# A change to a kernel

A Trainium2 kernel in raw Bass. Each change is traced through the code before it is run; then its result is given, and at the end why.

## The inputs

The reference program's inputs, by name, type and shape:

~~~text
x: float32 [32, 128, 128]
cond_1024: float32 [32, 128]
L0_cond_W: float32 [128, 256]
L0_cond_b: float32 [128]
L0_cond_alpha: float32 [128]
L0_attn_Wq: float32 [128, 128]
L0_attn_bq: float32 [128]
L0_attn_Wk: float32 [128, 128]
L0_attn_bk: float32 [128]
L0_attn_Wv: float32 [128, 128]
L0_attn_bv: float32 [128]
L0_attn_Wo: float32 [128, 128]
L0_attn_bo: float32 [128]
L0_attn_rel_k_emb: float32 [257, 8]
L0_attn_rel_v_emb: float32 [257, 8]
L0_cond2_Wx: float32 [128, 128]
L0_cond2_Wh: float32 [128, 128]
L0_cond2_b: float32 [128]
L0_ffn_router_w: float32 [8, 128]
L0_ffn_expert_w1: float32 [8, 512, 128]
L0_ffn_expert_b1: float32 [8, 512]
L0_ffn_expert_w2: float32 [8, 128, 512]
L0_ffn_expert_b2: float32 [8, 128]
~~~

## The kernel

This version passes the check below. Parts that the changes do not touch are left out, as marked.

~~~python
from contextlib import ExitStack
import concourse.bass as bass
from concourse import mybir
F32 = mybir.dt.float32
BF16 = mybir.dt.bfloat16
F16 = mybir.dt.float16
U32 = mybir.dt.uint32
I32 = mybir.dt.int32
ALU = mybir.AluOpType
ACT = mybir.ActivationFunctionType
AX = mybir.AxisListType
P = 128
B = 32
T = 128
D = 128
H = 16
DH = D // H
QUAD = 4
NHG = H // QUAD
BANK = 512
# ... lines 21 to 23 left out
TC = BANK // B
NCH = T // TC
JT = BANK // P
GB = 8
NG = B // GB
# ... lines 29 to 35 left out
NP = 3
KS = NP * NP * DH
def build(nc, a):
    with ExitStack() as ctx:
        def sb(name, shape, dt=F32):
            return ctx.enter_context(nc.sbuf_tensor(name, shape, dt))
        def sem(name):
            return ctx.enter_context(nc.semaphore(name))
        s2_dram = nc.dram_tensor("s2_scratch", (H * B, T, T), F32).ap()
        w2_dram = nc.dram_tensor("w2_scratch", (T * DH, H * B), F32).ap()
        qtb_dram = nc.dram_tensor("qtb_scratch", (NCH, NP, DH * H, BANK), BF16).ap()
        qbt_dram = nc.dram_tensor("qbt_scratch", (NP, DH * H, B * T), BF16).ap()
        kbt_dram = nc.dram_tensor("kbt_scratch", (NP, DH * H, B * T), BF16).ap()
        rk_dram = nc.dram_tensor("rk_scratch", (NP, NP, DH, REL), BF16).ap()
        ident = sb("ident", [P, P])
# ... lines 51 to 62 left out
        VW = NP * (DH + 1)
        V27 = sba("V27", [P, B, H, NP, DH + 1], BF16)
        relv27 = sba("relv27", [P, T, NP, DH + 1], BF16)
# ... lines 66 to 71 left out
        rk = sbs("rk", [DH, REL])
        rkp = sbs("rkp", [DH, NP, REL], BF16)
        relkS = sbs("relkS", [KS, REL], BF16)
        relv = sbs("relv", [P, T, DH])
        qf = sbs("qf", [P, B, TC])
        kf = sbs("kf", [P, B, TC])
        qp = [sbs(f"qp{i}", [P, NP, BANK], BF16) for i in range(2)]
        qfull = sbs("qfull", [P, NP, B, T], BF16)
        kfull = sbs("kfull", [P, NP, B, T], BF16)
        QS2 = [sbs(f"QS2_{i}", [KS, H, BANK], BF16) for i in range(2)]
        SETS = TC // 4
        stage = [sbs(f"s2stage{i}", [P, NHG, 4, T]) for i in range(SETS)]
        vf = [relv[:, i * 4 * H:(i + 1) * 4 * H, :] for i in range(2)] + [sbs("vf2", [P, 4 * H, DH])[:]]
        ps = [ctx.enter_context(nc.psum_tensor(f"bank{i}", [P, BANK], F32)) for i in range(8)]
# ... lines 86 to 127 left out
        def v_part(g, n):
            return V27[:, 4 * g:4 * g + 4].rearrange("p b h n d -> p (b h) n d")[:, :, n, 0:DH]
        def macros(eng, step):
            step(0, 0, True, False, False)
            step(0, 1, True, True, False)
            with eng.Fori(1, NCH // 2) as i:
# ... lines 134 to 137 left out
        with nc.Block() as block:
            @block.sync
            def _(sp):
# ... lines 141 to 148 left out
                win = bass.AP(a["relv"].tensor, 0, [[DH, P], [1, T * DH]])
                sp.dma_start(relv[:].rearrange("p q d -> p (q d)"), win).then_inc(s_rel_in, 16)
                for dst, src in ((wq[:], a["wq"]), (wk[:], a["wk"]), (wv[:], a["wv"]), (wo[:], a["wo"]),
                                 (wx2[:], a["wx2"]), (wh2[:], a["wh2"]),
                                 (ident[:], a["ident"]), (bv_bc[:], a["bv"].partition_broadcast(P))):
# ... lines 154 to 164 left out
                def step(i, r, scan_on, proj_on, rel_on):
# ... lines 166 to 170 left out
                    if proj_on:
# ... lines 172 to 182 left out
                        for n in range(NP):
                            sp.dma_start(QS2[o][n * NP * DH:(n + 1) * NP * DH], qtb_dram[bass.ds(m - 1, 1)].rearrange(
                                "c i (d h) x -> (c i d) h x", h=H)).then_inc(s_qs[o], 16)
# ... lines 186 to 248 left out
            def _(act):
# ... lines 250 to 254 left out
                def step(i, r, scan_on, proj_on, rel_on):
                    m = i * 2 + r
                    for j in range(TC):
                        if scan_on:
# ... lines 259 to 262 left out
                            act.activation(hs[:, bass.ds(t + 1, 1), :], pre[:, :, 1].unsqueeze(1), ACT.Tanh)\
# ... lines 264 to 275 left out
                    if proj_on and not scan_on:
                        act.wait_ge(s_rel, REL_LINKS)
                        for s in range(VG + 1):
                            if s < VG:
                                act.wait_ge(s_vf, s + 1)
                                act.activation(v_part(s, 0), vf[s % 3], ACT.Copy).then_inc(s_v0, 1)
                            if s >= 1:
                                act.wait_ge(s_vrest, s)
                                act.activation(v_part(s - 1, 1), vf[(s - 1) % 3], ACT.Copy).then_inc(s_v1p, 1)
# ... lines 285 to 290 left out
            def _(dve):
# ... lines 292 to 296 left out
                def step(i, r, scan_on, proj_on, rel_on):
                    m = i * 2 + r
                    if proj_on and not scan_on:
                        dve.wait_ge(s_rel, REL_LINKS)
                        for s in range(VG + 2):
                            if s < VG:
                                dve.wait_ge(s_vps, s + 1)
                                dve.tensor_tensor(vf[s % 3].rearrange("p (b h) d -> p b (h d)", b=4),
                                                  ps[s % 2][:].rearrange("p (b e) -> p b e", b=4),
                                                  bv_bc[:].unsqueeze(1).broadcast_to([P, 4, D]), ALU.add)\
                                    .then_inc(s_vf, 1)
                            if 1 <= s <= VG:
                                g = s - 1
                                dve.wait_ge(s_v0, g + 1)
                                dve.tensor_tensor(vf[g % 3], vf[g % 3], v_part(g, 0), ALU.subtract)\
                                    .then_inc(s_vrest, 1)
                            if s >= 2:
                                g = s - 2
                                dve.wait_ge(s_v1p, g + 1)
                                dve.tensor_tensor(v_part(g, 2), vf[g % 3], v_part(g, 1), ALU.subtract)\
                                    .then_inc(s_vp, 1)
                                dve.wait_ge(s_vp, g + 1)
                    for j in range(TC):
                        if scan_on:
                            t = m * TC + j
                            dve.wait_ge(s_h, t + 1)
                            if j == 0:
                                dve.tensor_scalar(x0[:, :, :, 1], xT[:, bass.ds(t, TC), :], 1.0, None, ALU.mult)\
                                    .then_inc(s_x0, 1)
                                dve.wait_ge(s_x0, m + 1)
                            dve.tensor_scalar(gl[:, :, 1].unsqueeze(1), hs[:, bass.ds(t, 1), :], leak[:, 0:1], None,
                                              ALU.mult).then_inc(s_leaked, 1)
                            dve.wait_ge(s_leaked, t + 1)
                            dve.wait_ge(s_gate, t + 1)
                            dve.tensor_tensor_scan(pre[:].rearrange("p b x -> p (b x)"),
                                                   x0[:, j].rearrange("p b x -> p (b x)"),
                                                   gl[:].rearrange("p b x -> p (b x)"), 0.0, ALU.mult, ALU.add)\
                                .then_inc(s_pre, 1)
                        if rel_on:
                            c = m - 2
                            dve.wait_ge(s_s2, c * TC + j + 2)
                            if j % 4 == 0:
                                dve.wait_ge(s_s2w[j // 4], c * 16 + 16)
                            dve.tensor_copy(stage[j // 4][:, :, j % 4, :],
                                            ps[4 + j % 4][:].rearrange("p (g k) -> p g k", k=T)).then_inc(s_s2c, 1)
                macros(dve, step)
            @block.gpsimd
            def _(pool):
                pool.sem_inc(s_qp, 1)
                pool.sem_inc(s_kp, 1)
                def split(parts, rest, link, last):
                    link(pool.tensor_copy(parts[0], rest))
                    link(pool.tensor_tensor(rest, rest, parts[0], ALU.subtract))
                    link(pool.tensor_copy(parts[1], rest))
                    last(pool.tensor_tensor(parts[2], rest, parts[1], ALU.subtract))
                n_rel = [0]
                def rel_link(op):
                    n_rel[0] += 1
                    op.then_inc(s_rel, 1)
                    pool.wait_ge(s_rel, n_rel[0])
                pool.wait_ge(s_rel_in, 32)
                split([rkp[:, n, :] for n in range(NP)], rk[:], rel_link, lambda op: op.then_inc(s_rkp, 1))
                for t9 in (V27[:].rearrange("p b h n d -> p (b h) n d"), relv27[:]):
                    pool.memset(t9[:, :, 0, DH:], 1.0)
                    rel_link(pool.memset(t9[:, :, 1:, DH:], 0.0))
                split([relv27[:, :, n, 0:DH] for n in range(NP)], relv[:], rel_link, rel_link)
                assert n_rel[0] == REL_LINKS
                def step(i, r, scan_on, proj_on, rel_on):
                    if not proj_on:
                        return
                    m = i * 2 + r
                    o = 1 - r
                    fill = i if r else i - 1
                    ts = bass.ds((m - 1) * TC, TC)
                    n = [0]
                    def link(op):
                        n[0] += 1
                        op.then_inc(s_pc, 1)
                        pool.wait_ge(s_pc, (m - 1) * PLINKS + n[0])
                        pool.sem_inc(s_pass, 1)
                    pool.wait_ge(s_qf, m + 1)
                    pool.wait_ge(s_qw[o], fill * 16 + 16)
                    pool.sem_inc(s_pass, 1)
                    split([qp[o][:, x, :] for x in range(NP)], qf[:].rearrange("p b t -> p (b t)"), link,
                          lambda op: op.then_inc(s_qp, 1))
                    pool.wait_ge(s_qp, m + 1)
                    pool.sem_inc(s_pass, 1)
                    link(pool.tensor_copy(qfull[:, :, :, ts], qp[o][:].rearrange("p i (b t) -> p i b t", t=TC)))
                    pool.wait_ge(s_kf, m + 1)
                    pool.sem_inc(s_pass, 1)
                    split([kfull[:, x, :, ts] for x in range(NP)], kf[:], link, lambda op: op.then_inc(s_kp, 1))
                    assert n[0] == PLINKS
                macros(pool, step)
        scan.close()
        with ExitStack() as st4:
            def sb4(name, shape, dt=F32):
                return st4.enter_context(nc.sbuf_tensor(name, shape, dt))
            HH = H // 2
            NU = 2 * GB
            RING = 4
            LEAD = 3
            PAIRS = GB // 2
# ... lines 399 to 418 stand in the diff
            s_add = sem("scores_summed")
            s_max = sem("row_maxima_ready")
            s_sub = sem("maxima_subtracted")
# ... lines 422 to 428 stand in the diff
            s_w1t = sem("value_product_transposed")
            s_w1c = sem("value_product_stored")
            s_w2 = sem("relative_value_product_ready")
            s_v2 = sem("relative_value_product_chain")
            s_w2n = sem("relative_value_product_normalised")
            s_w2t = sem("relative_value_product_transposed")
            s_w2c = sem("relative_value_product_copied")
            s_w2d = [sem(f"relative_value_product_written{i}") for i in range(2)]
            s2_in = s2_dram.rearrange("(h p r) q k -> q h p r k", h=H, r=2)
            PRIME = 2 * 4
            with nc.Block() as block:
                @block.sync
                def _(sp):
                    def load_stacks(g, p):
                        at = bass.ds((g * PAIRS + p) * (2 * T), 2 * T)
                        for j in range(NP):
                            rows = slice(j * NP * DH, (j + 1) * NP * DH)
                            sp.dma_start(QS[p % 2][rows], qbt_dram[:, :, at].rearrange("i (d h) x -> (i d) h x", h=H))\
                              .then_inc(s_qks[p % 2], 16)
                            key = kbt_dram[j:j + 1, :, at].rearrange("j (d h) x -> j d h x", h=H)
                            sp.dma_start(KSt[p % 2][rows], key.broadcast_to([NP, DH, H, 2 * T]))\
                              .then_inc(s_qks[p % 2], 16)
                    with sp.Fori(0, 2) as gp:
                        with sp.Fori(0, 2) as gm:
                            g = gp * 2 + gm
                            for u in range(NU):
                                if u % 4 == 0:
                                    sp.wait_ge(s_s1, g * NU + (u - 4 + PRIME))
                                    sp.sem_inc(s_spass, 1)
                                    load_stacks(g, u // 4)
                                sp.wait_ge(s_add, g * NU + u + 1)
                                sp.sem_inc(s_spass, 1)
                                half = u % 2
                                src = s2_in[:, bass.ds(gm * GB + u // 2, 1), half * HH:(half + 1) * HH,
                                            bass.ds(gp, 1), :]
                                sp.dma_start(s2t[u % RING][:], src.rearrange("q a p r k -> q (a p r) k"))\
# ... lines 465 to 476 stand in the diff
                    pe.sem_inc(s_tr, 2 * RING)
                    pe.sem_inc(s_w2, 1)
                    def content_scores(g, u):
                        bl, half = u // 2, u % 2
                        if u % 4 == 0:
                            p = bl // 2
                            pe.wait_ge(s_qks[p % 2], (g * (PAIRS // 2) + p // 2 + 1) * (32 * NP))
                        pe.wait_ge(s_add, g * NU + u - 1 + RING)
                        x = slice(bl % 2 * T, (bl % 2 + 1) * T)
                        for h in range(HH):
                            mm = pe.matmul(ps[2 * (u % 2) + h // 4][:, h % 4 * T:(h % 4 + 1) * T],
                                           QS[bl // 2 % 2][:, half * HH + h, x],
                                           KSt[bl // 2 % 2][:, half * HH + h, x], start=True, stop=True)
                        mm.then_inc(s_s1, 1)
                    def group(g, last):
                        for s in range(NU + 2):
                            if s < NU - LEAD:
                                content_scores(g, s + LEAD)
                            elif s < NU and not last:
                                content_scores(g + 1, s + LEAD - NU)
                            if s < NU:
                                pe.wait_ge(s_exp, g * NU + s + 1)
# ... lines 499 to 513 stand in the diff
                                        mm = pe.matmul(ps[6][:, h * VW:(h + 1) * VW], part[:, bl * H + h, :],
                                                       V27[:, bass.ds(g * GB + bl, 1), h].rearrange(
                                                           "p b n d -> p (b n d)"),
                                                       start=(part is PTh), stop=(part is PTl))
                                mm.then_inc(s_w1, 1)
                            if s >= 3 and s % 2:
                                bl = (s - 3) // 2
                                pe.wait_ge(s_w1n, g * GB + bl + 2)
# ... lines 522 to 528 stand in the diff
                                if c == 0:
                                    pe.wait_ge(s_w1c, g * GB + GB + 1)
                                elif c >= 2:
                                    pe.wait_ge(s_w2n, g * NQC + c)
                                for j in range(QC):
                                    q = QC * c + j
                                    for part in (PTh, PTl):
                                        mm = pe.matmul(ps[7 - c % 2][:, j * VW:(j + 1) * VW], part[:, :, q],
                                                       relv27[:, T - 1 - q].rearrange("p n d -> p (n d)"),
                                                       start=(part is PTh), stop=(part is PTl))
                                mm.then_inc(s_w2, 1)
                            if c >= 2:
                                n = c - 2
# ... lines 542 to 548 stand in the diff
                    with pe.Fori(0, NG - 1) as g:
                        group(g, last=False)
                    group(NG - 1, last=True)
                @block.vector
                def _(dve):
                    dve.sem_inc(s_add, RING)
                    dve.sem_inc(s_w1n, 1)
                    dve.sem_inc(s_ptl, 1)
                    dve.sem_inc(s_w2n, 1)
                    def normalise(s_chain, links, bank, n, summed, rec, out, ready):
                        parts = ps[bank][:, 0:n * VW].rearrange("p (n x d) -> p n d x", x=NP, d=DH + 1)
                        dve.tensor_reduce(summed[:], parts, AX.X, ALU.add).then_inc(s_chain, 1)
                        dve.wait_ge(s_chain, links + 1)
                        dve.reciprocal(rec[:].unsqueeze(2), summed[:, :, DH:]).then_inc(s_chain, 1)
                        dve.wait_ge(s_chain, links + 2)
                        dve.tensor_tensor(out[:], summed[:, :, 0:DH], rec[:].unsqueeze(2).broadcast_to([P, n, DH]),
                                          ALU.mult).then_inc(ready, 1)
                    def scores(g, u):
                        r = u % RING
                        dve.wait_ge(s_s1, g * NU + u + 1 + PRIME)
                        dve.wait_ge(s_s2l[r], (g * (NU // RING) + u // RING + 1) * 16)
                        dve.wait_ge(s_tr, (g * NU + u + 1) * 2)
                        for x in range(2):
                            op = dve.tensor_tensor(sc[r][:, 4 * x:4 * x + 4, :],
                                                   ps[2 * (u % 2) + x][:].rearrange("p (h k) -> p h k", k=T),
                                                   s2t[r][:, 4 * x:4 * x + 4, :], ALU.add)
                        op.then_inc(s_add, 1)
                        dve.wait_ge(s_add, g * NU + u + 1 + RING)
                        dve.tensor_reduce(mx[r][:], sc[r][:], AX.X, ALU.max).then_inc(s_max, 1)
                    def group(g, last):
                        for s in range(NU + 1):
                            if s < NU - LEAD:
# ... lines 581 to 593 stand in the diff
                                bl = (s - 2) // 2
# ... lines 595 to 606 stand in the diff
                        group(g, last=False)
                    group(NG - 1, last=True)
                @block.scalar
                def _(act):
                    act.sem_inc(s_w2c, 1)
                    act.sem_inc(s_w1c, 1)
                    for r in range(2):
                        act.sem_inc(s_w2d[r], 16)
                    act.preload_act_table_set("exp_and_others")
                    def numerators(g, u):
                        act.wait_ge(s_sub, g * NU + u + 1)
                        act.activation(sc[u % RING][:], sc[u % RING][:], ACT.Exp, scale=DH ** -0.5).then_inc(s_exp, 1)
                    def group(g, last):
                        for s in range(NU + 2):
                            for x in range(2):
                                if s >= NU:
                                    break
                                act.wait_ge(s_tr, (g * NU + s + RING) * 2 + x + 1)
                                if s == 0 and x == 0:
                                    act.wait_ge(s_w2, g * NQC + 1)
# ... lines 627 to 632 stand in the diff
                                numerators(g + 1, s + LEAD - 1 - NU)
                            if s >= 3 and s % 2:
                                bl = (s - 3) // 2
                                act.wait_ge(s_w1t, g * GB + bl + 1)
                                act.activation(OT1[:, bass.ds(g * GB + bl, 1), :], ps[7][:, 0:T].unsqueeze(1), ACT.Copy)\
                                   .then_inc(s_w1c, 1)
                        for n in range(NQC):
                            act.wait_ge(s_w2t, g * NQC + n + 1)
                            act.wait_ge(s_w2d[n % 2], (g * (NQC // 2) + n // 2) * 16 + 16)
                            act.activation(w2s[n % 2][:], ps[4 + n % 2][:, 0:P], ACT.Copy).then_inc(s_w2c, 1)
                            act.wait_ge(s_w2c, g * NQC + n + 2)
                            act.dma_start(w2_dram[n * P:(n + 1) * P, bass.ds(g * P, P)], w2s[n % 2][:])\
                               .then_inc(s_w2d[n % 2], 16)
                    for u in range(LEAD - 1):
                        numerators(0, u)
                    with act.Fori(0, NG - 1) as g:
                        group(g, last=False)
                    group(NG - 1, last=True)
                    for r in range(2):
                        act.wait_ge(s_w2d[r], 16 * NG * (NQC // 2) + 16)
        att.close()
        x1r = sb("x1r", [P, NT, D])
        with ExitStack() as st5:
            OT2 = st5.enter_context(nc.sbuf_tensor("OT2", [P, T, B], F32))
            s_ot2 = sem("relative_value_outputs_loaded")
            s_y = sem("output_projection_ready")
            s_x1 = sem("residual_ready")
            s_x1t = sem("residual_transposed")
            s_x1r = sem("residual_rows_ready")
            with nc.Block() as block:
                w2_in = w2_dram.rearrange("(q d) (h b) -> h d q b", d=DH, b=B)
                @block.sync
                def _(sp):
                    for h in range(0, H, 2):
                        sp.dma_start(OT2[h * DH:(h + 1) * DH, :, :], w2_in[h]).then_inc(s_ot2, 16)
                @block.scalar
                def _(act):
                    for h in range(1, H, 2):
                        act.dma_start(OT2[h * DH:(h + 1) * DH, :, :], w2_in[h]).then_inc(s_ot2, 16)
                    for c in range(NCH):
                        act.wait_ge(s_x1t, c + 1)
                        act.activation(x1r[:, c * JT:(c + 1) * JT, :], ps[2 + c % 2][:].rearrange("p (j d) -> p j d", d=D),
                                       ACT.Copy).then_inc(s_x1r, 1)
                @block.tensor
                def _(pe):
                    pe.wait_ge(s_ot2, 16 * H)
                    for c in range(NCH + 1):
                        if c < NCH:
                            ts = slice(c * TC, (c + 1) * TC)
                            if c >= 2:
                                pe.wait_ge(s_x1, c - 1)
                            pe.matmul(ps[c % 2][:], wo[:], OT1[:, :, ts].rearrange("p b t -> p t b"), start=True, stop=False)
                            pe.matmul(ps[c % 2][:], wo[:], OT2[:, ts, :], start=False, stop=True).then_inc(s_y, 1)
                        if c >= 1:
                            n = c - 1
                            pe.wait_ge(s_x1, n + 1)
                            if n >= 2:
                                pe.wait_ge(s_x1r, n - 1)
                            x1 = xT[:, n * TC:(n + 1) * TC, :].rearrange("p t b -> p (t b)")
                            for j in range(JT):
                                mm = pe.transpose(ps[2 + n % 2][:, j * P:(j + 1) * P], x1[:, j * P:(j + 1) * P], ident[:])
                            mm.then_inc(s_x1t, 1)
                @block.vector
                def _(dve):
                    for c in range(NCH):
                        ts = slice(c * TC, (c + 1) * TC)
                        dve.wait_ge(s_y, c + 1)
                        dve.scalar_tensor_tensor(out=xT[:, ts, :].rearrange("p t b -> p (t b)"), in0=ps[c % 2][:],
                                                 scalar=cols[:, 4:5], in1=xT[:, ts, :].rearrange("p t b -> p (t b)"),
                                                 op0=ALU.add, op1=ALU.add).then_inc(s_x1, 1)
        xg_dram = nc.dram_tensor("expert_inputs", (E * CAP + NULL * P, D + 1), F32).ap()
        yg_dram = nc.dram_tensor("expert_outputs", (2 * N + (E + NULL) * P, D), F32).ap()
        h2 = sb("h2", [P, T + 1, B])
        w1a = sb("w1a", [P, E, FF + FC])
        w2all = sb("w2all", [P, E, FC * D + D])
        rwT = sb("rwT", [P, E])
        upper = sb("upper", [P, P])
        ones = sb("ones", [P, P])
        iota = sb("iota", [P, E])
        ebase = sb("ebase", [P, E])
# ... lines 713 to 730 left out
        xc = sb("xc", [P, BANK])
        rows = [sb(f"rows{i}", [P, 2 * JT, D + 1]) for i in range(2)]
        slotu = [sb(f"slotu{i}", [P, 2 * JT], U32) for i in range(2)]
        top = sb("top", [P, JT, 8])
# ... lines 735 to 773 left out
        def steps2(eng, step):
            step(0, 0, True, False)
            step(0, 1, True, True)
            with eng.Fori(1, NCH // 2) as i:
# ... lines 778 to 780 left out
        with nc.Block() as block:
# ... lines 782 to 808 left out
            def _(pe):
                pe.wait_ge(s_c2, 16)
                def step(i, r, scan_on, route_on):
# ... lines 812 to 815 left out
                    for j in range(TC):
# ... lines 817 to 825 left out
                        if 2 <= j < 2 + JT:
# ... lines 827 to 834 left out
                            mm = pe.transpose(ps[3][:, k * P:(k + 1) * P], tile, ident[:])
# ... lines 836 to 845 left out
            def _(act):
# ... lines 847 to 849 left out
                def step(i, r, scan_on, route_on):
                    m = i * 2 + r
                    for j in range(TC):
                        if scan_on:
                            t = m * TC + j
                            act.wait_ge(s_r, t + 1)
                            act.activation(h2[:, bass.ds(t + 1, 1), :], ps[j % 2][:, 0:B].unsqueeze(1), ACT.Tanh,
# ... lines 857 to 862 left out
            def _(pool):
# ... lines 864 to 868 left out
                def step(i, r, scan_on, route_on):
# ... lines 870 to 876 left out
                    for k in range(2 * JT):
                        pool.indirect_dma_start(xg_dram, bass.IndirectOffsetOnAxis(slotu[o][:, k:k + 1], 0),
                                                rows[o][:, k, :], None).then_inc(s_sc, 16)
# ... lines 880 to 883 left out
            def _(dve):
# ... lines 885 to 889 left out
                def step(i, r, scan_on, route_on):
# ... lines 891 to 900 left out
                    def over_e(v):
                        return v.unsqueeze(len(v.shape)).broadcast_to([*v.shape, E])
# ... lines 903 to 911 left out
                    dve.tensor_tensor(lg[:], lgc[:], over_e(small[:, 0, :]), ALU.subtract).then_inc(s_ea, 1)
# ... lines 913 to 916 left out
                    for x in range(2):
                        op = dve.tensor_tensor(sel[:, x], iota[:].unsqueeze(1).broadcast_to([P, JT, E]),
                                               topf[:, :, x:x + 1].broadcast_to([P, JT, E]), ALU.is_equal)
# ... lines 920 to 923 left out
                    for x in range(2):
                        dve.tensor_copy(rows[o][:, x * JT:(x + 1) * JT, 0:D], ps[3][:].rearrange("p (j d) -> p j d", d=D))
                    link(dve.tensor_copy(rows[o][:, :, D].bitcast(U32), destf[:]))
                    link(dve.tensor_scalar(destf[:], destf[:], float(BANK), None, ALU.add))
                    dve.wait_ge(s_eb, c + 1)
                    dve.tensor_reduce(small[:, 0, :], ex[:], AX.X, ALU.add)
                    link(dve.tensor_tensor(exs[:], sel[:], ex[:].unsqueeze(1).broadcast_to([P, 2, JT, E]), ALU.mult))
# ... lines 931 to 935 left out
                    dve.tensor_tensor(wts[:, :, bass.ds(c * JT, JT)], er[:],
                                      small[:, 3, :].unsqueeze(1).broadcast_to([P, 2, JT]), ALU.mult)
# ... lines 938 to 944 left out
                    link(dve.tensor_tensor(exs[:], sel[:], pos[:].unsqueeze(1).broadcast_to([P, 2, JT, E]), ALU.mult))
# ... lines 946 to 957 left out
                tlink(dve.tensor_tensor(cnt[:], offs[:, 0, :], ebase[:], ALU.subtract))
                tlink(dve.tensor_tensor(gt[:], cnt[:].unsqueeze(2).broadcast_to([P, E, MT]),
                                        mult[:].unsqueeze(1).broadcast_to([P, E, MT]), ALU.is_gt))
                tlink(dve.tensor_reduce(nt[:], gt[:], AX.X, ALU.add))
                dve.tensor_scalar(adj[:], nt[:], float(-P), float(CAP), ALU.mult, ALU.add)
                tlink(dve.tensor_tensor(nte[:], tri[:], nt[:].unsqueeze(1).broadcast_to([P, E, E]), ALU.mult))
                tlink(dve.tensor_reduce(cum[:], nte[:], AX.X, ALU.add))
                tlink(dve.tensor_tensor(ge[:], tiles[:].unsqueeze(2).broadcast_to([P, NS, E]),
                                        cum[:].unsqueeze(1).broadcast_to([P, NS, E]), ALU.is_ge))
                tlink(dve.tensor_tensor(gm[:], ge[:], adj[:].unsqueeze(1).broadcast_to([P, NS, E]), ALU.mult))
# ... lines 968 to 993 left out
        def over_tiles(eng, step):
            for k in range(RX):
                step(0, k, k, True, True)
            with eng.Fori(1, NS // RX - 1) as i:
# ... lines 998 to 1002 left out
        with nc.Block() as block:
            @block.sync
            def _(sp):
# ... lines 1006 to 1013 left out
                with sp.Fori(1, NS // RX) as i:
# ... lines 1015 to 1017 left out
            def _(pe):
                pe.sem_inc(s_up, 2)
                pe.sem_inc(s_dn, 2)
                def turn(i, k, s):
                    pe.wait_ge(s_xr[k % RX], i * 16 + 16)
                    pe.wait_ge(s_xt, s + 1)
                    pe.transpose(ps[k % 2][:, 0:P], xr[k % RX][:, 0:D], ident[:]).then_inc(s_tx, 1)
# ... lines 1025 to 1049 left out
            def _(act):
# ... lines 1051 to 1058 left out
                def weights(k, s):
# ... lines 1060 to 1062 left out
                    act.activation(w1b[k % 2][:].unsqueeze(1), w1a[:, bass.ds(e, 1), :], ACT.Copy).then_inc(s_w1, 1)
# ... lines 1064 to 1084 left out
            def _(dve):
# ... lines 1086 to 1091 left out
                def weights(k, s):
# ... lines 1093 to 1095 left out
                    dve.tensor_scalar(w2b[k % 2][:].unsqueeze(1), w2all[:, bass.ds(e, 1), :], 1.0, None, ALU.mult)\
# ... lines 1097 to 1117 left out
        with nc.Block() as block:
            @block.sync
            def _(sp):
                yin = yg_dram[0:2 * N, :].rearrange("(x c j p) d -> c x p j d", x=2, j=JT, p=P)
                with sp.Fori(0, NCH // RY) as i:
# ... lines 1123 to 1130 left out
            def _(dve):
                dve.sem_inc(s_o1, RY)
                with dve.Fori(0, NCH // RY) as i:
                    for k in range(RY):
                        c = i * RY + k
                        dve.wait_ge(s_yb[k], i * 32 + 32)
                        for x in range(2):
                            for j in range(JT):
                                row = x1r[:, bass.ds(c * JT + j, 1), :]
                                op = dve.scalar_tensor_tensor(out=row, in0=yb[k][:, x, j, :].unsqueeze(1),
# ... lines 1141 to 1148 left out
            def _(act):
                with act.Fori(0, NCH // 2) as i:
# ... lines 1151 to 1159 left out
def kernel(x, cond_1024, L0_cond_W, L0_cond_b, L0_cond_alpha, L0_attn_Wq, L0_attn_bq, L0_attn_Wk, L0_attn_bk,
# ... lines 1161 to 1167 left out
    dh = np.arange(P).reshape(H, DH).T.ravel()
    arrays = {
# ... lines 1170 to 1179 left out
        "ident": np.eye(P, dtype=np.float32),
# ... lines 1181 to 1203 left out
~~~

## The check

Each version is built for the chip and then run in the instruction-level simulator with its race detector on. The run must end, and the outputs must be finite and agree with the reference within bounds. A version can fail by a data race, a semaphore race, a deadlock, NaN or inf, wrong values, a read of memory that it has not written, or a refusal by the build. The simulator fills memory that was never written with NaN and refuses most reads of bytes that still belong to an earlier tile.

## Change 1, to the kernel above

~~~diff
--- before.py
+++ after.py
@@ -399,20 +399,18 @@
             PSCALE = 1024.0
             PTh = sb4("PTh", [P, P, T], F16)
             PTl = sb4("PTl", [P, P, T], F16)
+            pf = [sb4(f"pf{i}", [P, BANK]) for i in range(2)]
             QS = [sb4(f"QS{i}", [KS, H, 2 * T], BF16) for i in range(2)]
             KSt = [sb4(f"KS{i}", [KS, H, 2 * T], BF16) for i in range(2)]
             s2t = [sb4(f"s2t{i}", [P, HH, T]) for i in range(RING)]
             sc = [sb4(f"sc{i}", [P, HH, T]) for i in range(RING)]
             mx = [sb4(f"mx{i}", [P, HH]) for i in range(RING)]
-            w1s = [sb4(f"w1s{i}", [P, H, DH + 1]) for i in range(2)]
-            w1n = [sb4(f"w1n{i}", [P, H, DH]) for i in range(2)]
-            rc1 = [sb4(f"rc1_{i}", [P, H]) for i in range(2)]
-            QC = 16
+            wsum = [sb4(f"wsum{i}", [P, H, DH + 1]) for i in range(2)]
+            wnorm = [sb4(f"wnorm{i}", [P, H, DH]) for i in range(2)]
+            wrec = [sb4(f"wrec{i}", [P, H]) for i in range(2)]
+            QC = H
             NQC = T // QC
-            w2a = [sb4(f"w2a{i}", [P, QC, DH + 1]) for i in range(2)]
-            w2n = [sb4(f"w2n{i}", [P, QC, DH]) for i in range(2)]
             w2s = [sb4(f"w2s{i}", [P, P]) for i in range(2)]
-            rc2 = [sb4(f"rc2_{i}", [P, QC]) for i in range(2)]
             s_qks = [sem(f"operand_stacks_loaded{i}") for i in range(2)]
             s_s1 = sem("content_scores_ready")
             s_s2l = [sem(f"relative_scores_loaded{i}") for i in range(RING)]
@@ -422,7 +420,9 @@
             s_exp = sem("exp_ready")
             s_tr = sem("exp_transposed")
             s_pth = sem("first_parts_ready")
-            s_ptl = sem("second_parts_ready")
+            s_ptl = sem("second_parts_ready_vector")
+            s_pf = sem("transposed_numerators_copied")
+            s_ptp = sem("second_parts_ready_gpsimd")
             s_w1 = sem("value_product_ready")
             s_v1 = sem("value_product_chain")
             s_w1n = sem("value_product_normalised")
@@ -465,12 +465,28 @@
                                   .then_inc(s_s2l[u % RING], 16)
                 @block.gpsimd
                 def _(pool):
-                    with pool.Fori(0, NG) as g:
-                        for u in range(NU):
-                            pool.wait_ge(s_max, g * NU + u + 1)
-                            pool.tensor_tensor(sc[u % RING][:], sc[u % RING][:],
-                                               mx[u % RING][:].unsqueeze(2).broadcast_to([P, HH, T]), ALU.subtract)\
-                                .then_inc(s_sub, 1)
+                    pool.sem_inc(s_ptp, 2)
+                    def shift(g, u):
+                        pool.wait_ge(s_max, g * NU + u + 1)
+                        pool.tensor_tensor(sc[u % RING][:], sc[u % RING][:],
+                                           mx[u % RING][:].unsqueeze(2).broadcast_to([P, HH, T]), ALU.subtract)\
+                            .then_inc(s_sub, 1)
+                    def group(g, last):
+                        for s in range(NU):
+                            if s < NU - LEAD:
+                                shift(g, s + LEAD)
+                            elif not last:
+                                shift(g + 1, s + LEAD - NU)
+                            rows = slice(s * HH + 4, s * HH + 8)
+                            pool.wait_ge(s_pf, g * NU + s + 1)
+                            pool.tensor_tensor(PTl[:, rows, :].rearrange("p h q -> p (h q)"), pf[s % 2][:],
+                                               PTh[:, rows, :].rearrange("p h q -> p (h q)"), ALU.subtract)\
+                                .then_inc(s_ptp, 1)
+                    for u in range(LEAD):
+                        shift(0, u)
+                    with pool.Fori(0, NG - 1) as g:
+                        group(g, last=False)
+                    group(NG - 1, last=True)
                 @block.tensor
                 def _(pe):
                     pe.sem_inc(s_s1, PRIME)
@@ -499,15 +515,18 @@
                                 if s == 0:
                                     pe.wait_ge(s_w2c, g * NQC + 1)
                                 for x in range(2):
-                                    if s:
-                                        pe.wait_ge(s_ptl, (g * NU + s) * 2 + x)
+                                    if s and not x:
+                                        pe.wait_ge(s_ptl, g * NU + s + 1)
+                                    if s and x:
+                                        pe.wait_ge(s_pf, g * NU + s)
                                     for j in range(4):
                                         mm = pe.transpose(ps[4 + x][:, j * T:(j + 1) * T],
                                                           sc[s % RING][:, 4 * x + j, :], ident[:])
                                     mm.then_inc(s_tr, 1)
                             if s >= 2 and s % 2 == 0:
                                 bl = (s - 2) // 2
-                                pe.wait_ge(s_ptl, (g * NU + s) * 2 + 1)
+                                pe.wait_ge(s_ptl, g * NU + s + 1)
+                                pe.wait_ge(s_ptp, g * NU + s + 2)
                                 pe.wait_ge(s_w1n, g * GB + bl + 1)
                                 for h in range(H):
                                     for part in (PTh, PTl):
@@ -522,7 +541,7 @@
                                 if bl == 0:
                                     pe.wait_ge(s_w2n, g * NQC + 1)
                                 pe.wait_ge(s_w1c, g * GB + bl + 1)
-                                pe.transpose(ps[7][:, 0:T], w1n[bl % 2][:].rearrange("p h d -> p (h d)"), ident[:])\
+                                pe.transpose(ps[7][:, 0:T], wnorm[bl % 2][:].rearrange("p h d -> p (h d)"), ident[:])\
                                   .then_inc(s_w1t, 1)
                         for c in range(NQC + 2):
                             if c < NQC:
@@ -542,7 +561,7 @@
                                 pe.wait_ge(s_w2n, g * NQC + c)
                                 if n >= 2:
                                     pe.wait_ge(s_w2c, g * NQC + n)
-                                pe.transpose(ps[4 + n % 2][:, 0:P], w2n[n % 2][:].rearrange("p q d -> p (q d)"),
+                                pe.transpose(ps[4 + n % 2][:, 0:P], wnorm[n % 2][:].rearrange("p q d -> p (q d)"),
                                              ident[:]).then_inc(s_w2t, 1)
                     for u in range(LEAD):
                         content_scores(0, u)
@@ -581,13 +600,11 @@
                                 scores(g, s + LEAD)
                             elif s < NU and not last:
                                 scores(g + 1, s + LEAD - NU)
-                            for x in range(2):
-                                if s == NU:
-                                    break
-                                rows = slice(s * HH + 4 * x, s * HH + 4 * x + 4)
-                                dve.wait_ge(s_pth, (g * NU + s) * 2 + x + 1)
+                            if s < NU:
+                                rows = slice(s * HH, s * HH + 4)
+                                dve.wait_ge(s_pth, (g * NU + s) * 2 + 1)
                                 dve.scalar_tensor_tensor(out=PTl[:, rows, :].rearrange("p h q -> p (h q)"),
-                                                         in0=ps[4 + x][:], scalar=PSCALE,
+                                                         in0=ps[4][:], scalar=PSCALE,
                                                          in1=PTh[:, rows, :].rearrange("p h q -> p (h q)"),
                                                          op0=ALU.mult, op1=ALU.subtract).then_inc(s_ptl, 1)
                             if s >= 2 and s % 2 == 0:
@@ -595,12 +612,12 @@
                                 dve.wait_ge(s_w1, g * GB + bl + 1)
                                 if bl >= 2:
                                     dve.wait_ge(s_w1t, g * GB + bl - 1)
-                                normalise(s_v1, (g * GB + bl) * 2, 6, H, w1s[bl % 2], rc1[bl % 2], w1n[bl % 2], s_w1n)
+                                normalise(s_v1, (g * GB + bl) * 2, 6, H, wsum[bl % 2], wrec[bl % 2], wnorm[bl % 2], s_w1n)
                         for c in range(NQC):
                             dve.wait_ge(s_w2, g * NQC + c + 2)
                             if c >= 2:
                                 dve.wait_ge(s_w2t, g * NQC + c - 1)
-                            normalise(s_v2, (g * NQC + c) * 2, 7 - c % 2, QC, w2a[c % 2], rc2[c % 2], w2n[c % 2], s_w2n)
+                            normalise(s_v2, (g * NQC + c) * 2, 7 - c % 2, QC, wsum[c % 2], wrec[c % 2], wnorm[c % 2], s_w2n)
                     for u in range(LEAD):
                         scores(0, u)
                     with dve.Fori(0, NG - 1) as g:
@@ -627,6 +644,9 @@
                                 act.activation(PTh[:, s * HH + 4 * x:s * HH + 4 * x + 4, :],
                                                ps[4 + x][:].rearrange("p (h q) -> p h q", q=T), ACT.Copy,
                                                scale=PSCALE).then_inc(s_pth, 1)
+                            if s < NU:
+                                act.wait_ge(s_ptp, g * NU + s + 1)
+                                act.activation(pf[s % 2][:], ps[5][:], ACT.Copy, scale=PSCALE).then_inc(s_pf, 1)
                             if s < NU - LEAD + 1:
                                 numerators(g, s + LEAD - 1)
                             elif s < NU and not last:
~~~

### Trace

1. The diff, hunk by hunk.
- Allocation: adds `pf[0..1]` [P,512] F32. `w1s/w2a`, `w1n/w2n` and `rc1/rc2` merge into `wsum`, `wnorm` and `wrec`; `QC = H` = 16.
- Semaphores: adds `s_pf` and `s_ptp`; `s_ptl` now counts one per unit.
- Gpsimd: `shift` runs LEAD = 3 ahead, then writes PTl rows s*8+4..s*8+7 from `pf` and PTh. `s_ptp` is seeded with 2.
- Tensor: new waits before the transposes into banks 4 and 5 and before the value matmuls; both output transposes read `wnorm`.
- Vector: only the x=0 half of PTl; both normalise calls use the shared buffers.
- Scalar: waits `s_ptp`, copies bank 5 into `pf[s % 2]`, increments `s_pf`.

2. Shapes and legality. With HH=8, rows s*8+4..+8 hold 4*128 = 512 elements, matching `pf`; s=15 ends at row 128. DVE covers s*8..s*8+3, so PTl is fully written. Gpsimd operands are `pf`, PTh and PTl, all SBUF; the PSUM read of bank 5 is on ScalarE, which may read it. The F32 minus F16 subtraction gives 1024*x - PTh, the former formula, with `scale=PSCALE` applied in the copy. QC=16 leaves NQC=8 and all [P,16,9] and [P,16,8] shapes unchanged.

3. Is `pf` overwritten too early? ACT waits `s_ptp >= g*NU + s + 1`. The seed is 2, and Pool step k raises it to g*NU+k+3. At g=0: s=0 needs 1 and s=1 needs 2, both met by the seed. s=2 needs 3, which is Pool step 0, the reader of `pf[0]`. s=15 needs 16, Pool step 13. At g=1, s=0 needs 17, Pool step 14 of group 0, again the same buffer. The wait is exact.

4. Does Pool see PTh? It waits `s_pf >= g*NU+s+1`, not `s_pth`. The PTh x=1 activation precedes the `pf` activation on ACT. The Trainium skill's PSUM page says the ScalarE queue is strict FIFO and that engine-attached updates fire on completion, so the later activation's increment follows the earlier one's work. `pf[s % 2]` itself is written by the incrementing instruction. The copy's source, bank 5, is ready because the x=1 turn waited `s_tr >= (g*NU+s+RING)*2+2`, the seed 8 plus both transposes.

5. Banks 4 and 5 reused by PE. Bank 4 at step s: `s_ptl >= g*NU+s+1`. Seed 1 plus DVE steps through s-1 gives exactly that; DVE had waited for ACT's x=0 read through `s_pth`. At s=1, g=0 the need is 2: seed 1 plus step 0. The DVE wait `(g*NU+s)*2+1` still matches two PTh increments per unit. Bank 5: `s_pf >= g*NU+s` means ACT's second read at s-1 has completed, with its first read ahead of it. DVE no longer reads bank 5. At s=0, `s_w2c >= g*NQC+1` covers the preceding group's last bank 4/5 copies.
The tail transposes also enter bank 4 at c=2 and bank 5 at c=3. PE's s=16 waited `s_ptl` g*NU+17 (DVE step 15) and `s_ptp` g*NU+18 (Pool step 15, hence its `s_pf`). Both banks are drained.

6. Value matmuls at even s read rows up to s*8-1. At s=2, g=0, `s_ptl >= 3` is seed 1 plus two and `s_ptp >= 4` is seed 2 plus two. At s=8 the needs are 9 and 10, steps 0..7. At s=16 they are 17 and 18. PTh x=0 is covered through DVE's read and x=1 through Pool's. The relative-value matmuls come after s=16.

7. Are PTh and PTl overwritten while the group's c-loop reads them? ACT at s=0, x=0 waits `s_w2 >= g*NQC+1`; with seed 1 this means all eight chunks of the previous group. DVE's write waits the following `s_pth`, Pool's write waits `s_pf`, both downstream of it.

8. Shared `wnorm`. c=0 writes `wnorm[0]`, last read by the bl=6 transpose. DVE waits `s_w2 >= g*NQC+2`, signalled after PE passed `s_w1c >= g*GB+GB+1`, that is all eight transposes copied. c=1 on `wnorm[1]`, last read for bl=7, is later still. For c>=2, `s_w2t >= g*NQC+c-1` covers transpose c-2. In the opposite direction, bl=0 of the next group overwrites the buffer of n=6: `s_w1 >= g*GB+1` comes from PE at s=2, after PE's s=0 wait for `s_w2c` g*NQC+1, all eight copies. bl=1 over n=7 is covered likewise; bl>=2 has `s_w1t`.

9. Shared `wsum` and `wrec`. They are private to DVE. bl=6 last reads buffer 0; c=0 rewrites it after a wait on `s_w2`, whose PE chain includes `s_w1n` for bl=6 and 7. In the next group, bl=0 waits `s_w1`, behind PE's `s_w2n >= g*NQC+9` of the old group. Reads after writes are closed inside `normalise` by `s_chain` waits; `s_v1` and `s_v2` remain separate with unchanged counts.

10. Could the new Pool order deadlock? Pool step s needs `s_max(s+3)`, from DVE step s before its `s_pth` wait, then `s_pf(s)`. ACT `pf` at s needs Pool step s-2, and numerators(s+2) needs the shift in Pool step s-1. PE transposes at s need numerators(s) from ACT step s-2 and `pf` from ACT step s-1. DVE scores(s+3) need transposes s-1: `(u+1)*2` = 2s+8 = 8+2s. PE's even-step `s_ptp` wait needs Pool step s-1, which needs scores(s+2) from DVE step s-1, which in turn need content scores issued at PE step s-1. Every edge goes back a step or sits earlier in the same step.
At the group boundary, Pool s=13 shifts (g+1,0) and ACT s=14 consumes it; Pool s=12 shifts (g,15). The peeled group 3 shifts nothing beyond. Priming covers 0..2. No cycle appears.

11. `sc` and `mx` lifetimes. scores(u) rewrites ring slot u%4 only after `s_tr >= (g*NU+u+1)*2`, the transposes of u-4, which follow exp and sub. Running ahead in `shift` adds no access outside that chain. Each of `s_pf`, `s_ptp` and `s_ptl` has one incrementing engine, and its seed precedes its work.

12. Space per partition. The stage holds PTh+PTl 65536, pf 4096, QS+KSt 32768, s2t+sc 32768, mx 128, wsum+wnorm+wrec 2304, w2s 1024: 138624. V27 is 27648 and relv27 6912. xT and OT1, taken from their indexing as 16384 each, plus ident, wq, wk, wv, wo, wx2, wh2 and bv_bc at 512 each if all live, add 36864. The sum is 210048 against about 212992. The change adds 4096 and drops 2304, net 1792. Small unseen tensors in omitted lines must fit in about 2.9 KB; this cannot be formed completely, but nothing printed exceeds it.

13. Weighing. No race, count error, cycle or value change was found. The riskiest new access is Pool's read of PTh x=1 with only `s_pf` waited; `pool.wait_ge(s_pf, g * NU + s + 1)` closes it through ACT's FIFO order. The remaining doubt is the partly hidden SBUF total. The version is expected to pass.

Verdict before the run: it passes the check (chance of passing: 86 in 100).

### Result

The version passed the check.

## Why change 1 passed

A near version was refused by the build:

~~~text
AssertionError: ran out of SBUF while allocating tensor w2s0 (dt.float32[128, 128]); need 512B, have 416B (base=228928, top=229344)
  line 1224, in kernel: build(nc, a)
  line 415, in build: w2s = [sb4(f"w2s{i}", [P, P]) for i in range(2)]
  line 393, in sb4: return st4.enter_context(nc.sbuf_tensor(name, shape, dt))
~~~

From that version to this one:

~~~diff
--- before.py
+++ after.py
@@ -406,13 +406,10 @@
             sc = [sb4(f"sc{i}", [P, HH, T]) for i in range(RING)]
             mx = [sb4(f"mx{i}", [P, HH]) for i in range(RING)]
-            w1s = [sb4(f"w1s{i}", [P, H, DH + 1]) for i in range(2)]
-            w1n = [sb4(f"w1n{i}", [P, H, DH]) for i in range(2)]
-            rc1 = [sb4(f"rc1_{i}", [P, H]) for i in range(2)]
-            QC = 16
+            wsum = [sb4(f"wsum{i}", [P, H, DH + 1]) for i in range(2)]
+            wnorm = [sb4(f"wnorm{i}", [P, H, DH]) for i in range(2)]
+            wrec = [sb4(f"wrec{i}", [P, H]) for i in range(2)]
+            QC = H
             NQC = T // QC
-            w2a = [sb4(f"w2a{i}", [P, QC, DH + 1]) for i in range(2)]
-            w2n = [sb4(f"w2n{i}", [P, QC, DH]) for i in range(2)]
             w2s = [sb4(f"w2s{i}", [P, P]) for i in range(2)]
-            rc2 = [sb4(f"rc2_{i}", [P, QC]) for i in range(2)]
             s_qks = [sem(f"operand_stacks_loaded{i}") for i in range(2)]
             s_s1 = sem("content_scores_ready")
@@ -545,5 +542,5 @@
                                     pe.wait_ge(s_w2n, g * NQC + 1)
                                 pe.wait_ge(s_w1c, g * GB + bl + 1)
-                                pe.transpose(ps[7][:, 0:T], w1n[bl % 2][:].rearrange("p h d -> p (h d)"), ident[:])\
+                                pe.transpose(ps[7][:, 0:T], wnorm[bl % 2][:].rearrange("p h d -> p (h d)"), ident[:])\
                                   .then_inc(s_w1t, 1)
                         for c in range(NQC + 2):
@@ -565,5 +562,5 @@
                                 if n >= 2:
                                     pe.wait_ge(s_w2c, g * NQC + n)
-                                pe.transpose(ps[4 + n % 2][:, 0:P], w2n[n % 2][:].rearrange("p q d -> p (q d)"),
+                                pe.transpose(ps[4 + n % 2][:, 0:P], wnorm[n % 2][:].rearrange("p q d -> p (q d)"),
                                              ident[:]).then_inc(s_w2t, 1)
                     for u in range(LEAD):
@@ -616,10 +613,10 @@
                                 if bl >= 2:
                                     dve.wait_ge(s_w1t, g * GB + bl - 1)
-                                normalise(s_v1, (g * GB + bl) * 2, 6, H, w1s[bl % 2], rc1[bl % 2], w1n[bl % 2], s_w1n)
+                                normalise(s_v1, (g * GB + bl) * 2, 6, H, wsum[bl % 2], wrec[bl % 2], wnorm[bl % 2], s_w1n)
                         for c in range(NQC):
                             dve.wait_ge(s_w2, g * NQC + c + 2)
                             if c >= 2:
                                 dve.wait_ge(s_w2t, g * NQC + c - 1)
-                            normalise(s_v2, (g * NQC + c) * 2, 7 - c % 2, QC, w2a[c % 2], rc2[c % 2], w2n[c % 2], s_w2n)
+                            normalise(s_v2, (g * NQC + c) * 2, 7 - c % 2, QC, wsum[c % 2], wrec[c % 2], wnorm[c % 2], s_w2n)
                     for u in range(LEAD):
                         scores(0, u)
~~~

The change passes because one set of small buffers now serves both products. The code and the message decide it: the stage's tensors must fit below `top=229344`. `pf` adds 4096 bytes per partition. With separate `w2a` (1152) and `w2n` (1024) also allocated, the near version reached `w2s0` with 416 bytes free and needed 512. The two `w2s` and two `rc2` tensors needed 1152, so it was 736 short. Merging into `wsum`, `wnorm` and `wrec` drops 2304 and leaves 1568 free.

The reuse could have broken `wnorm`, which PE reads while DVE moves between products. At c=0, `dve.wait_ge(s_w2, g * NQC + c + 2)` is met only after PE passed `pe.wait_ge(s_w1c, g * GB + GB + 1)`, so all eight value-product transposes have been copied. Chunks from c=2 on also wait on `s_w2t`. The next group's first two `wnorm` writes follow `s_w1`, behind PE's `pe.wait_ge(s_w2c, g * NQC + 1)`, which means all eight relative-product copies are done. Taking `QC = H` keeps both uses the same shape. `wsum` and `wrec` stay private to DVE.

On a chip. No chip run of this version is shown, and a pass in the simulator leaves that open.

The trace in hindsight. The forecast was right. Steps 8 and 9 decided the sharing, and steps 3 to 6 closed `pf` and its banks. No step that the verdict rests on is false; step 11 speaks of a seed for each of `s_pf`, `s_ptp` and `s_ptl`, but `s_pf` has none and its waits need none. Step 12 rested on left-out lines and guessed sizes for `xT` and `OT1`; its printed arithmetic, 138624 and 210048, recounts correctly. The result settles its open doubt: the unseen tensors fit, and the message fixes the margin at 1568 bytes. Step 12 gave the saving of 2304 but did not name the merge as what makes room for `pf`.

To carry over. When scratch buffers of two phases are merged to make room for a new one, add up the bytes freed against those added, then check for each merged buffer, in both directions, that the last read of one phase is waited for before the first write of the other.
